# A change to a kernel

A Trainium2 kernel in Tile for eight cores. Each change is traced through the code before it is run; then its result is given, and at the end why.

## The inputs

From the reference program:

~~~python
kernel_name = 'mk_conv_preact_d2_conv_nchw48_2c24cf'
~~~

The reference program's inputs, by name, type and shape, before any split over the cores:

~~~text
x: bfloat16 [2, 48, 512, 512]
L0_conv_qkv_w: bfloat16 [144, 48, 1, 1]
L0_conv_dw_w: bfloat16 [144, 1, 3, 3]
L0_conv_proj_w: bfloat16 [48, 48, 1, 1]
L0_conv_temperature: bfloat16 [8, 1, 1]
L1_conv_down_w: bfloat16 [48, 48, 5]
L1_conv_down_b: bfloat16 [48]
L1_conv_right_w: bfloat16 [48, 48, 5]
L1_conv_right_b: bfloat16 [48]
L1_conv_left_w: bfloat16 [48, 48, 5]
L1_conv_left_b: bfloat16 [48]
~~~

## The kernel

This version passes the check below. Parts that the changes do not touch are left out, as marked.

~~~python
import numpy as np
from concourse import mybir, bass
from concourse.libnrt import PhysicalAddress, get_dma_mask_from_physical, logical_to_physical_core_id
from concourse.kernels.custom_comms.mesh import tile_mesh_allgather_device, tile_mesh_alltoall_device
BF = mybir.dt.bfloat16
F32 = mybir.dt.float32
ALU = mybir.AluOpType
ACTF = mybir.ActivationFunctionType
AX = mybir.AxisListType
GROUPS = [list(range(8))]
W = 16
NR = 64
def input_shard_spec():
    return {}
def _bf(a):
    import ml_dtypes
    return np.ascontiguousarray(a).astype(ml_dtypes.bfloat16)
def _consts(nc):
    c = {}
    sel = np.zeros((9, 64, 100), np.float32)
    for ni in range(2):
        for nj in range(2):
# ... lines 23 to 50 left out
    c["i96f"] = nc.inline_tensor(np.eye(96, dtype=np.float32), name="c_i96f")
    c["i96"] = nc.inline_tensor(_bf(np.eye(128)[:, :96]), name="c_i96")
    ones = np.ones((34, 514), np.float32)
    ones[:, 0] = 0
# ... lines 55 to 57 left out
    for cp in range(2):
        for rp in range(2):
            for ch in range(48):
                st[cp * 48 + ch, cp, rp, rp * 48 + ch] = 1
    c["st"] = nc.inline_tensor(_bf(st), name="c_st")
    mk = np.ones((8, 128, 4), np.float32)
    mk[0, :, 0] = 0
    mk[7, :, 1] = 0
    mk[:, :, 2] = 1 - mk[:, :, 1]
    c["mk"] = nc.inline_tensor(mk, name="c_mk")
    return c
def _phys(arm, rank):
    base = arm.logical - arm.logical % 8
    return logical_to_physical_core_id(base + rank, arm.node_id_4, trn_type="TRN2")
def _engines(src, dst, n):
    m = get_dma_mask_from_physical(src, dst)
    es = [e for e in range(16) if m >> e & 1]
    assert len(es) >= n
    return sum(1 << e for e in es[:n])
def _pass(cc, k):
    return cc.remote_sem_update_broadcast(cc.sems[k]).ins.remote_sem_inc()
def _ring_send(tc, cc, plans):
    for arm in tc.SwitchCoreId([mybir.EngineType.Pool], n=512):
        r = arm.logical % 8
        for dst, src, shift, sem, n in plans:
            pd = _phys(arm, (r + shift) % 8)
            pa = PhysicalAddress.from_phys(pd)
            cc.remote_dma(dst, src, remote_sem=sem, pid=pa.pnc, routing_id=pa.rid,
                          dma_engine_mask=_engines(arm.pa.phys, pd, n))
def _rsqrt_affine(nc, pool, s, eps, P, ab, tag):
    t = pool.tile([P, 2], F32, name="rs_" + tag)
    nc.vector.tensor_tensor(out=t[:, 0:1], in0=s[:, 0:1], in1=s[:, 0:1], op=ALU.mult)
    nc.vector.tensor_tensor(out=t[:, 1:2], in0=s[:, 1:2], in1=t[:, 0:1], op=ALU.subtract)
    nc.vector.tensor_scalar(out=t[:, 1:2], in0=t[:, 1:2], scalar1=0.0, scalar2=eps, op0=ALU.max, op1=ALU.add)
    nc.scalar.activation(out=t[:, 0:1], in_=t[:, 1:2], func=ACTF.Sqrt)
    nc.vector.reciprocal(out=ab[:, 0:1], in_=t[:, 0:1])
    nc.vector.scalar_tensor_tensor(out=ab[:, 1:2], in0=s[:, 0:1], scalar=-1.0, in1=ab[:, 0:1],
                                   op0=ALU.mult, op1=ALU.mult)
def _stats_gather(tc, pool, raw, P, tag):
    nc = tc.nc
    mine = pool.tile([128, 2], F32, name="sm_" + tag)
    every = pool.tile([128, 8, 2], F32, name="se_" + tag)
    nc.vector.memset(mine[:], 0.0)
    nc.vector.tensor_copy(out=mine[0:P, 0:1], in_=raw[0:P, 0:1])
    nc.vector.scalar_tensor_tensor(out=mine[0:P, 1:2], in0=raw[0:P, 0:1], scalar=raw[0:P, 0:1], in1=raw[0:P, 1:2],
                                   op0=ALU.mult, op1=ALU.add)
    tile_mesh_allgather_device(tc, every[:], mine[:], "R p f -> S p R f", replica_groups=GROUPS)
    return every
def _stats_reduce(tc, pool, pp, every, mavg, PO, tag):
    nc = tc.nc
    ps = pp.tile([128, 512], F32, name="ps")
    K = mavg.shape[0]
    nc.tensor.matmul(ps[0:PO, 0:16], lhsT=mavg[:], rhs=every[0:K].rearrange("p r k -> p (r k)"), start=True, stop=True)
    s = pool.tile([PO, 2], F32, name="ss_" + tag)
    nc.vector.tensor_reduce(out=s[:], in_=ps[0:PO, 0:16].rearrange("p (r k) -> p k r", k=2), axis=AX.X, op=ALU.add)
    return s
KB_X, KB_Y, KB_BAND, KB_XP, KB_QK, KB_VST, KB_SQ = 0, 35072, 71936, 90368, 103168, 115456, 121600
KB_H4, KB_U, KB_XC, KB_SM = 133888, 150272, 175360, 191744
KB_A = (0, 41280)
KB_W = (82560, 99072)
KB_SB, KB_O1, KB_DP = 115584, 156544, 199552
NA = 160
def kernel(tc, ins, outs):
    nc = tc.nc
    out = outs[0]
    C = _consts(nc)
    pid = nc.partition_id()
    spid = nc.sync.partition_id()
    E = {"C": C, "pid": pid, "spid": spid, "sent": 0, "out": out}
    E["gath"] = [[nc.dram_tensor(f"gath{b}{a}", [2, 48, 64, 512], BF) for a in range(4)] for b in range(2)]
    E["x1d"] = nc.dram_tensor("x1d", [2, 96, NR, 256], BF)
    E["hrd"] = [nc.dram_tensor(f"hrd{b}", [96, W, 256], BF) for b in range(2)]
    E["vd"] = nc.dram_tensor("vd", [2, 2, 24, 16, 4, 512], BF)
    E["od"] = nc.dram_tensor("od", [2, 48, 16, 2048], BF)
    E["xts"] = [nc.dram_tensor(f"xts{b}", [8, 96, 32 * 64], BF) for b in range(2)]
    E["xtr"] = [nc.dram_tensor(f"xtr{b}", [8, 96, 32 * 64], BF) for b in range(2)]
    with tc.sbuf_pool(name="const", bufs=1) as cp, tc.sbuf_pool(name="arena", bufs=1) as ar, \
            tc.psum_pool(name="pp", bufs=6) as pp, tc.psum_pool(name="pg", bufs=1) as pg:
        E.update(cp=cp, ar=ar, pp=pp, pg=pg)
        mk = cp.tile([128, 4], F32, name="mk")
        E["mk"] = mk
        xp0 = _load_x(tc, ins, 0, E, KB_X)
        nc.scalar.dma_start(out=mk[:], in_=C["mk"][bass.ds(pid, 1)].rearrange("o p f -> (o p) f"))
        _mask_x(tc, E, xp0)
        _setup_a(tc, ins, E)
        raw = _bn(tc, E, xp0, 0, 113)
        _run(raw, 32)
        w1 = [_gn1(tc, E, next(raw), 0)]
        _setup_b(tc, ins, E)
        ET = mybir.EngineType
        with tc.manual_schedule(engines={ET.PE, ET.Activation, ET.DVE, ET.Pool}):
            g = _conv(tc, E, 0, xp0, w1[0], lambda pr: _reload_x(tc, ins, 1, E, xp0, pr))
            _run(g, 22)
            xs1 = _load_s(tc, ins, 1, E, KB_H4)
            _setup_c(tc, ins, E)
            _run(g, 22)
            raw = _bn(tc, E, xs1, 1, 112)
            _merge(g, 44, raw, 32)
            stat = _gn1(tc, E, next(raw), 1, True)
            _run(g, 22)
            w1.append(stat())
            _setup_e(tc, ins, E)
            _run(g, 22)
            _setup_d(tc, ins, E)
            _masked(tc, E)
            _run(g)
            g2 = _conv(tc, E, 1, xp0, w1[1], None)
            _run(g2, 12)
            _run(g)
            p = _post(tc, ins, E, 0)
            _run(p, 1)
            g = g2
            _run(g, 48)
            _merge(g, 100, p, PN)
            _run(g)
            _run(g)
            q = _post(tc, ins, E, 1)
            _run(q, 1)
            g0 = _l1(tc, E, 0)
            _run(g0, 32)
            _run(p)
            _merge(g0, 60, q, 156, True)
            _run(q)
            _run(q)
            _race(E, g0, _l1(tc, E, 1), 4.0, 0.0)
PN = 150
def _race(E, g0, g1, r0, r1):
    t, ready, gens, held = 0.0, [r0, r1], [g0, g1], [False, False]
    while gens[0] or gens[1]:
        live = [b for b in range(2) if gens[b]]
        now = [b for b in live if ready[b] <= t and not (held[b] and E["sent"] < 2)]
        if not now:
            t = min(ready[b] for b in live if ready[b] > t)
            continue
        b = now[0]
        v = next(gens[b], "end")
        if v == "tail":
            held[b], v = True, 0.0
        if v == "end":
            gens[b] = None
            continue
        ready[b] = max(t + 0.66, t + (v or 0.0))
        t += 0.45 if v is None else 0.0
def _run(g, n=1 << 30):
    for _ in range(n):
        v = next(g, g)
        if v is g or v == "tail":
            return False
    return True
def _merge(a, na, b, nb, short=False):
    done, live = 0, True
    for k in range(1, na + 1):
        if short and not live:
            return
        _run(a, 1)
        while live and done * na < k * nb:
            done += 1
            live = _run(b, 1)
def _ld(E, nc, shape, dt, src, name, pool=None, eng=None, **kw):
    t = (pool or E["cp"]).tile(shape, dt, name=name, **kw)
    (eng or nc.sync).dma_start(out=t[:], in_=src)
    return t
def _load_x(tc, ins, b, E, off):
    nc = tc.nc
    x, pid, C = ins["x"], E["pid"], E["C"]
    t = E["ar"].tile([113, 34, 514], BF, name="xpad", offset=off)
    r0 = pid * 64
    q = nc.sync
    for k in range(2):
        q.dma_start(out=t[0:48, 1 + 16 * k:17 + 16 * k, 1:513], in_=x[b, :, bass.ds(r0 + 16 * k, 16), :])
        q.dma_start(out=t[64:112, 1 + 16 * k:17 + 16 * k, 1:513], in_=x[b, :, bass.ds(r0 + 32 + 16 * k, 16), :])
    q.dma_start(out=t[49:64, 0:32, 1:513], in_=x[b, 0:15, 0:32, :])
    q.dma_start(out=t[49:64, 32:34, 1:513], in_=x[b, 0:15, 0:2, :])
    q.dma_start(out=t[48:49, :, :], in_=C["ones"][:].unsqueeze(0))
    q.dma_start(out=t[112:113, :, :], in_=C["ones"][:].unsqueeze(0))
    q.dma_start(out=t[0:48, 0:1, 1:513], in_=x[b, :, bass.ds((pid * 64 + 511) % 512, 1), :])
    q.dma_start(out=t[64:112, 33:34, 1:513], in_=x[b, :, bass.ds((pid * 64 + 64) % 512, 1), :])
    q.dma_start(out=t[0:48, 33:34, 1:513], in_=x[b, :, bass.ds(r0 + 32, 1), :])
    q.dma_start(out=t[64:112, 0:1, 1:513], in_=x[b, :, bass.ds(r0 + 31, 1), :])
    return t
def _reload_x(tc, ins, b, E, t, pr):
    nc = tc.nc
    x, pid = ins["x"], E["pid"]
    r0 = pid * 64
    q = nc.sync
    a, n = ((1, 7), (8, 8), (16, 8), (24, 10))[pr]
    m = n - (pr == 3)
    q.dma_start(out=t[0:48, a:a + n, 1:513], in_=x[b, :, bass.ds(r0 + a - 1, n), :])
    q.dma_start(out=t[64:112, a:a + m, 1:513], in_=x[b, :, bass.ds(r0 + 31 + a, m), :])
    if pr == 0:
        q.dma_start(out=t[0:48, 0:1, 1:513], in_=x[b, :, bass.ds((pid * 64 + 511) % 512, 1), :])
        q.dma_start(out=t[64:112, 0:1, 1:513], in_=x[b, :, bass.ds(r0 + 31, 1), :])
        nc.vector.tensor_scalar(out=t[0:49, 0, :], in0=t[0:49, 0, :], scalar1=E["mk"][0:49, 0:1], scalar2=None, op0=ALU.mult)
    if pr == 3:
        q.dma_start(out=t[64:112, 33:34, 1:513], in_=x[b, :, bass.ds((pid * 64 + 64) % 512, 1), :])
        nc.vector.tensor_scalar(out=t[64:113, 33, :], in0=t[64:113, 33, :], scalar1=E["mk"][64:113, 1:2], scalar2=None,
                                op0=ALU.mult)
def _mask_x(tc, E, t):
    nc, mk = tc.nc, E["mk"]
    for c in (0, 513):
        nc.gpsimd.memset(t[0:113, :, c:c + 1], 0.0)
    nc.vector.tensor_scalar(out=t[0:49, 0, :], in0=t[0:49, 0, :], scalar1=mk[0:49, 0:1], scalar2=None, op0=ALU.mult)
    nc.vector.tensor_scalar(out=t[64:113, 33, :], in0=t[64:113, 33, :], scalar1=mk[64:113, 1:2], scalar2=None, op0=ALU.mult)
def _load_s(tc, ins, b, E, off):
    nc = tc.nc
    x, pid = ins["x"], E["pid"]
    t = E["ar"].tile([112, 32, 512], BF, name="xs1", offset=off)
    nc.sync.dma_start(out=t[0:48], in_=x[b, :, bass.ds(pid * 64, 32), :])
    nc.sync.dma_start(out=t[64:112], in_=x[b, :, bass.ds(pid * 64 + 32, 32), :])
    nc.sync.dma_start(out=t[48:64], in_=x[b, 0:16, 0:32, :])
    return t
def _bn(tc, E, t, b, P):
    nc = tc.nc
    bs = E["cp"].tile([P, 32, 6], F32, name="bs")
    for k in range(32):
        nc.vector.bn_stats(out=bs[:, k, :], in_=t[:, 1 + k, 1:513] if P == 113 else t[:, k, :])
        yield
    raw = E["cp"].tile([P, 2], F32, name=f"raw{b}")
    nc.vector.bn_aggr(out=raw[:], in_=bs[:].rearrange("p a s -> p (a s)"))
    yield raw
def _setup_a(tc, ins, E):
    nc = tc.nc
    C, cp = E["C"], E["cp"]
    q = nc.scalar
    E["m1"] = _ld(E, nc, [128, 48], F32, C["m1"][:], "m1", eng=q)
    wt = cp.tile([48, 144], BF, name="wt")
    E["wtf"] = cp.tile([48, 144], F32, name="wtf")
    q.dma_start(out=wt[:], in_=ins["L0_conv_qkv_w"][:].rearrange("o c a b -> c (o a b)"))
    nc.vector.tensor_copy(out=E["wtf"][:], in_=wt[:])
    E["el"] = _ld(E, nc, [48, 113], F32, C["el"][:], "el", eng=q)
    E["oh"] = _ld(E, nc, [48, 113], F32, C["oh"][:], "oh", eng=q)
def _gn1(tc, E, raw, b, split=False):
    nc = tc.nc
    cp, pp = E["cp"], E["pp"]
    every = _stats_gather(tc, cp, raw, 112, f"g1{b}")
    def finish():
        return _gn1_finish(tc, E, every, b)
    return finish if split else finish()
def _gn1_finish(tc, E, every, b):
    nc = tc.nc
    cp, pp = E["cp"], E["pp"]
    s1 = _stats_reduce(tc, cp, pp, every, E["m1"], 48, f"g1{b}")
    ab = cp.tile([48, 2], F32, name="ab1")
    _rsqrt_affine(nc, cp, s1, 1e-5, 48, ab, "g1")
    L = cp.tile([48, 113], F32, name="L")
    nc.vector.tensor_scalar(out=L[:], in0=E["el"][:], scalar1=ab[:, 0:1], scalar2=None, op0=ALU.mult)
    nc.vector.scalar_tensor_tensor(out=L[:], in0=E["oh"][:], scalar=ab[:, 1:2], in1=L[:], op0=ALU.mult, op1=ALU.add)
    ps = pp.tile([128, 512], F32, name="ps")
    nc.tensor.matmul(ps[0:113, 0:144], lhsT=L[:], rhs=E["wtf"][:], start=True, stop=True)
    w1 = cp.tile([113, 144], BF, name=f"w1{b}")
    nc.vector.tensor_copy(out=w1[:], in_=ps[0:113, 0:144])
    return w1
def _setup_b(tc, ins, E):
    nc = tc.nc
    C, cp, ar, pp = E["C"], E["cp"], E["ar"], E["pp"]
    q = nc.scalar
    dwt = cp.tile([9, 144], BF, name="dwt")
    q.dma_start(out=dwt[:], in_=ins["L0_conv_dw_w"][:].rearrange("o a h w -> (a h w) o"))
    band = ar.tile([100, 144, 64], BF, name="band", offset=KB_BAND)
    sel = _ld(E, nc, [9, 64, 100], BF, C["sel"][:], "sel", pool=ar, offset=KB_Y, eng=q)
    for o0 in range(0, 64, 3):
        n = min(3, 64 - o0)
        ps = pp.tile([128, 512], F32, name="ps")
        for j in range(n):
            nc.tensor.matmul(ps[0:100, j * 144:(j + 1) * 144], lhsT=sel[:, o0 + j, :], rhs=dwt[:], start=True, stop=True)
        dst = band[:, :, o0:o0 + n].rearrange("k c o -> k o c")
        srcp = ps[0:100, 0:144 * n].rearrange("k (o c) -> k o c", o=n)
        if (o0 // 3) % 3 == 0:
            nc.vector.tensor_copy(out=dst, in_=srcp)
        else:
            nc.scalar.copy(out=dst, in_=srcp)
    E["band"] = band
    E["onesb"] = cp.tile([128, 1], BF, name="onesb")
    nc.gpsimd.memset(E["onesb"][:], 1.0)
def _setup_c(tc, ins, E):
    nc = tc.nc
    C, cp, ar, pp = E["C"], E["cp"], E["ar"], E["pp"]
    q = nc.sync
    E["i96"] = _ld(E, nc, [128, 96], BF, C["i96"][:], "i96", eng=q)
    E["st"] = _ld(E, nc, [128, 2, 2, 96], BF, C["st"][:], "st", eng=q)
    E["m2"] = _ld(E, nc, [96, 96], F32, C["m2"][:], "m2", eng=q)
    E["i96f"] = _ld(E, nc, [96, 96], F32, C["i96f"][:], "i96f", eng=q)
    pw = cp.tile([128, 96], BF, name="pw")
    nc.gpsimd.memset(pw[:], 0.0)
    for h in range(2):
        q.dma_start(out=pw[48 * h:48 * h + 48, 48 * h:48 * h + 48],
                    in_=ins["L0_conv_proj_w"][:].rearrange("o c a b -> c (o a b)"))
    E["pw"] = pw
    E["onesf"] = cp.tile([96, 96], F32, name="onesf")
    nc.gpsimd.memset(E["onesf"][:], 1.0)
    tmpb = cp.tile([96, 8], BF, name="tmpb")
    q.dma_start(out=tmpb[:], in_=ins["L0_conv_temperature"][:].rearrange("h a b -> (a b) h").broadcast_to([96, 8]))
    E["temp"] = cp.tile([96, 8], F32, name="temp")
    nc.gpsimd.tensor_copy(out=E["temp"][:], in_=tmpb[:])
    E["lw"], E["bias"], E["bt"], E["wl"] = [], [], [], []
    for n, nm in enumerate(("down", "right", "left")):
        bt = cp.tile([96, 1], BF, name="bb_" + nm)
        for h in range(2):
            q.dma_start(out=bt[48 * h:48 * h + 48, :], in_=ins[f"L1_conv_{nm}_b"][:].unsqueeze(1))
        E["bt"].append(bt)
        wl = ar.tile([48, 48, 7], BF, name=f"wl{n}", offset=KB_SM + 672 * n)
        nc.gpsimd.memset(wl[:], 0.0)
        q.dma_start(out=wl[:, :, 1:6], in_=ins[f"L1_conv_{nm}_w"][:])
        E["wl"].append(wl)
    E["ab2"] = [cp.tile([96, 2], F32, name=f"ab2_{b}") for b in range(2)]
def _setup_d(tc, ins, E):
    nc, ar = tc.nc, E["ar"]
    E["h4"] = ar.tile([128, 4, 2048], BF, name="h4", offset=KB_H4)
    E["xc"] = ar.tile([128, 2, 8, 2, 256], BF, name="xc", offset=KB_XC)
    for t in (E["h4"][96:128].rearrange("p a f -> p (a f)"), E["xc"][96:128].rearrange("p a b c f -> p (a b c f)")):
        nc.sync.dma_start(out=t, in_=ins["x"][0, 0:32, 0:16, :].rearrange("c h w -> c (h w)"))
def _setup_e(tc, ins, E):
    nc = tc.nc
    cp, ar, pp = E["cp"], E["ar"], E["pp"]
    q = nc.sync
    for n, nm in enumerate(("down", "right", "left")):
        bf = cp.tile([96, 1], F32, name="bf_" + nm)
        nc.vector.tensor_copy(out=bf[:], in_=E["bt"][n][:])
        E["bias"].append(bf)
        lw = cp.tile([128, 3, 96], BF, name="lw_" + nm)
        nc.gpsimd.memset(lw[96:128], 0.0)
        wl = E["wl"][n]
        mt = ar.tile([48, 3, 2, 2, 48], BF, name=f"mt{n}", offset=KB_SM + 2048 + 1152 * n)
        for po in range(2):
            nc.vector.tensor_copy(out=mt[:, :, po].rearrange("o d a c -> o c d a"),
                                  in_=wl[:, :, 1 - po:7 - po].rearrange("o c (d a) -> o c d a", a=2))
        ps = pp.tile([128, 512], F32, name="ps")
        for d in range(3):
            for po in range(2):
                nc.tensor.matmul(ps[0:96, (d * 2 + po) * 48:(d * 2 + po + 1) * 48],
                                 lhsT=mt[:, d, po].rearrange("o a c -> o (a c)"), rhs=E["i96"][0:48, 0:48],
                                 start=True, stop=True)
        nc.vector.tensor_copy(out=lw[0:96].rearrange("p d o -> p (d o)"), in_=ps[0:96, 0:288])
        E["lw"].append(lw)
class _Ev:
    def __init__(self, nc, pat):
        self.nc, self.pat, self.k = nc, pat, 0
    def __call__(self, dst, src):
        c = self.pat[self.k % len(self.pat)]
        self.k += 1
        if c == "D":
            self.nc.vector.tensor_copy(out=dst, in_=src)
        else:
            self.nc.scalar.copy(out=dst, in_=src)
def _conv(tc, E, b, xpad, w1, reload):
    nc = tc.nc
    ar, pp, pg = E["ar"], E["pp"], E["pg"]
    xap = xpad[:]
    G = []
    def gslot(h):
        gA, gB = G
        return gA[:, h * 96:(h + 1) * 96] if h < 5 else gB[:, (h - 5) * 96:(h - 4) * 96]
    ev = _Ev(nc, "DADADADAA")
    band, vd = E["band"], E["vd"]
    sqs, xps = {}, {}
    def im2col(pr, half):
        xp = ar.tile([113, 32, 100], BF, name="xp", bufs=2, offset=KB_XP)
        src = bass.AP(tensor=xap.tensor, offset=xap.offset + 8 * pr * 514 + 8 * 32 * half,
                      ap=[xap.ap[0], [8, 32], [514, 10], [1, 10]])
        nc.vector.tensor_copy(out=xp[:].rearrange("p j (r s) -> p j r s", s=10), in_=src)
        xps[pr, half] = xp
    def fold(pr):
        if pr >= 0:
            s = sqs[pr]
            nc.vector.tensor_tensor(out=s[:, 0:2], in0=s[:, 0:2], in1=s[:, 2:4], op=ALU.add)
            nc.vector.tensor_tensor(out=s[:, 0], in0=s[:, 0], in1=s[:, 1], op=ALU.add)
    def norms(pr):
        if pr < 0:
            return
        s = sqs[pr]
        for h in range(16):
            nc.tensor.matmul(G[1][:, 288 + h:289 + h], lhsT=s[:, 0, 6 * h:6 * h + 6, :].rearrange("p c i -> p (c i)"),
                             rhs=E["onesb"][:], start=False, stop=pr == 3 and h == 15)
    im2col(0, 0)
    im2col(0, 1)
    for pr in range(4):
        y = ar.tile([100, 128, 144], BF, name="y", offset=KB_Y)
        for half in range(2):
            xp = xps[pr, half]
            for j0 in range(0, 32, 3):
                n = min(3, 32 - j0)
                ps = [pp.tile([128, 512], F32, name="ps") for _ in range(2)]
                for j in range(n):
# ... lines 441 to 447 left out
        qk = ar.tile([128, 4, 96, 16], BF, name="qk", offset=KB_QK)
        for c0 in range(0, 96, 8):
            ps = pp.tile([128, 512], F32, name="ps")
# ... lines 451 to 461 left out
        vst = ar.tile([128, 24, 128], BF, name="vst", offset=KB_VST)
        for k0 in range(0, 24, 4):
            ps = pp.tile([128, 512], F32, name="ps")
# ... lines 465 to 476 left out
        if pr == 0:
            G.extend(pg.tile([96, 512], F32, name=nm) for nm in ("gA", "gB"))
            E["g"] = tuple(G)
        norms(pr - 1)
        sq = ar.tile([128, 4, 96, 16], BF, name="sq", offset=KB_SQ)
# ... lines 482 to 495 left out
def _post(tc, ins, E, b):
    nc = tc.nc
    cp, ar, pp = E["cp"], E["ar"], E["pp"]
    x, pid = ins["x"], E["pid"]
    gA, gB = E["g"]
    gm = ar.tile([96, 784], F32, name="gm", offset=KB_SM)
    nc.vector.tensor_copy(out=gm[:, 0:480], in_=gA[:, 0:480])
    nc.scalar.copy(out=gm[:, 480:784], in_=gB[:, 0:304])
    ge = ar.tile([96, 8, 784], F32, name="ge", offset=KB_U)
    tile_mesh_allgather_device(tc, ge[:], gm[:], "R p f -> S p R f", replica_groups=GROUPS)
    yield
    gs = ar.tile([96, 784], F32, name="gs", offset=KB_SM + 3136)
    nc.vector.tensor_reduce(out=gs[:], in_=ge[:].rearrange("p r f -> p f r"), axis=AX.X, op=ALU.add)
    yield
    rn = cp.tile([96, 16], F32, name="rn")
# ... lines 511 to 515 left out
    dk = ar.tile([96, 8, 96], F32, name="dk", offset=KB_SM)
# ... lines 517 to 519 left out
    for _ in range(10):
        yield
    for k in range(2):
        ps = pp.tile([128, 512], F32, name="ps")
# ... lines 524 to 528 left out
    mx = cp.tile([96, 8], F32, name="mx")
# ... lines 530 to 534 left out
    sm = cp.tile([96, 8], F32, name="smx")
    nc.vector.tensor_reduce(out=sm[:], in_=lg, axis=AX.X, op=ALU.add)
    nc.vector.reciprocal(out=sm[:], in_=sm[:])
    at = ar.tile([96, 8, 96], BF, name="at", offset=KB_SM)
    nc.vector.tensor_tensor(out=at[:], in0=lg, in1=sm[:].unsqueeze(2).broadcast_to([96, 8, 96]), op=ALU.mult)
    att = ar.tile([128, 8, 96], BF, name="att", offset=KB_SM + 6272)
    for _ in range(8):
        yield
    nc.vector.memset(att[96:128], 0.0)
    for k in range(2):
        ps = pp.tile([128, 512], F32, name="ps")
        for j in range(4):
            nc.tensor.matmul(ps[0:96, j * 96:(j + 1) * 96], lhsT=at[:, 4 * k + j, :], rhs=E["i96"][0:96], start=True, stop=True)
# ... lines 548 to 553 left out
    for h in range(8):
        vh, oh_ = h4[:, h % 2], h4[0:96, 2 + h % 2]
        nc.sync.dma_start(out=vh[0:96], in_=vd[b, h // 4, (h % 4) * 6:(h % 4) * 6 + 6].rearrange("k i n f -> (k i) (n f)"))
        for n in range(4):
            ps = pp.tile([128, 512], F32, name="ps")
            nc.tensor.matmul(ps[0:96, :], lhsT=att[:, h, :], rhs=vh[:, 512 * n:512 * n + 512], start=True, stop=True)
            ev(oh_[:, 512 * n:512 * n + 512], ps[0:96, :])
            yield
        nc.gpsimd.dma_start(out=od[b, 6 * h:6 * h + 6].rearrange("c i f -> (c i) f"), in_=oh_)
    for _ in range(8):
        yield
    bs2 = cp.tile([96, 32, 6], F32, name="bs")
    x1v = E["x1d"][b].rearrange("p (k s) f -> p k s f", s=8)
    xtv = E["xts"][b][:].rearrange("s p (a k t) -> a p s k t", a=4, k=8)
    nbs = 0
    for i2 in range(2):
        for ni in range(2):
# ... lines 571 to 573 left out
            for ip in range(2):
                i = 2 * i2 + ip
                xr = ar.tile([96, 8, 512], BF, name="xr", bufs=2, offset=KB_U)
                xsrc = x[b].rearrange("c (k s) w -> c k s w", s=8)[:, bass.ds(pid * 8, 8), 4 * ni + i, :]
                nc.sync.dma_start(out=xr[0:48], in_=xsrc)
                nc.sync.dma_start(out=xr[48:96, :, 0:511], in_=xsrc[:, :, 1:512])
                xra = xr[:]
                for j2 in range(2):
                    kp = (i2 * 8 + ni * 4 + ip * 2 + j2) % 8
                    pt = h4[:, kp // 2, 1024 * (kp % 2):1024 * (kp % 2) + 1024]
                    for jp in range(2):
                        nc.sync.dma_start(out=pt[48 * jp:48 * jp + 48],
                                          in_=od[b, :, i * 4 + j2 * 2 + jp, ni * 1024:(ni + 1) * 1024])
                    for nj in range(2):
                        rhs = bass.AP(tensor=xra.tensor, offset=xra.offset + 4 * nj + 2 * j2,
                                      ap=[xra.ap[0], [512, 4], [2048, 2], [8, 64]])
                        dst = bass.AP(tensor=xca.tensor, offset=xca.offset + ip * 256 + 2 * nj + j2,
                                      ap=[xca.ap[0], [512, 4], [2048, 2], [4, 64]])
                        ps = pp.tile([128, 512], F32, name="ps")
                        nc.tensor.matmul(ps[0:96, :], lhsT=E["pw"][:], rhs=pt[:, 512 * nj:512 * nj + 512],
                                         start=True, stop=nj == 1)
                        srcp = ps[0:96, :].rearrange("p (a g w) -> p a g w", a=4, g=2)
                        if nj == 0:
                            nc.tensor.matmul(ps[0:96, :], lhsT=E["i96"][0:96], rhs=rhs, start=False, stop=True)
                            nc.scalar.copy(out=dst, in_=srcp)
                        else:
                            nc.vector.tensor_tensor(out=dst, in0=srcp, in1=rhs, op=ALU.add)
                        yield
            nc.gpsimd.dma_start(out=x1v[:, :, 4 * ni + 2 * i2:4 * ni + 2 * i2 + 2, :], in_=xc[0:96])
            xt = ar.tile([96, 8, 8, 64], BF, name="xt", offset=KB_U + 16384)
            for k in range(0, 8, 2):
                for cpar in range(2):
                    ps = pp.tile([128, 512], F32, name="ps")
                    for rp in range(2):
                        nc.tensor.matmul(ps[0:96, :], lhsT=E["st"][:, cpar, rp, :], rhs=xc[:, k:k + 2, rp, :],
                                         start=rp == 0, stop=rp == 1)
                    dst = xt[:, :, k:k + 2, :].rearrange("p s q (w t) -> p q s w t", t=2)[:, :, :, :, cpar]
                    srcp = ps[0:96, :].rearrange("p (q s w) -> p q s w", q=2, s=8)
                    for qq in range(2):
                        ev(dst[:, qq], srcp[:, qq])
                    nc.vector.bn_stats(out=bs2[:, nbs, :], in_=xc[0:96, k + cpar].rearrange("p a f -> p (a f)"))
                    nbs += 1
                    yield
            nc.gpsimd.dma_start(out=xtv[a], in_=xt[:])
    raw2 = cp.tile([96, 2], F32, name="raw2")
    nc.vector.bn_aggr(out=raw2[:], in_=bs2[:].rearrange("p a s -> p (a s)"))
    every = _stats_gather(tc, cp, raw2, 96, f"g2{b}")
    for _ in range(36 if b else 16):
        yield
    s2 = _stats_reduce(tc, cp, pp, every, E["m2"], 96, f"g2{b}")
    _rsqrt_affine(nc, cp, s2, 1e-5, 96, E["ab2"][b], "g2")
    hrd = E["hrd"][b]
    with tc.collective(replica_groups=GROUPS, shared_outs=[hrd[:]], sems=2) as cc:
        ps_ = _pass(cc, 1)
        _ring_send(tc, cc, [(hrd[:], E["x1d"][b, :, 64 - W:64, :], 1, cc.sems[0], 8)])
        cc.wait_inc(cc.sems[0], 8, acquire=[hrd[:]])
        cc.wait_inc(cc.sems[1], ps_, acquire=[hrd[:]])
    yield "tail"
    tile_mesh_alltoall_device(tc, E["xtr"][b][:].rearrange("s p f -> (s p f)"), E["xts"][b][:].rearrange("s p f -> (s p f)"),
                              "R (S c) -> S (R c)", replica_groups=GROUPS)
def _masked(tc, E):
    nc = tc.nc
    E["lwm"], E["bm"] = [], []
    mk = E["mk"]
    for n, col in ((0, 0), (0, 1), (1, 0), (2, 1)):
        t = E["cp"].tile([128, 3, 96], BF, name=f"lwm{n}{col}")
        nc.gpsimd.tensor_scalar(out=t[:], in0=E["lw"][n][:], scalar1=mk[:, col:col + 1], scalar2=None, op0=ALU.mult)
        u = E["cp"].tile([96, 1], F32, name=f"bm{n}{col}")
        nc.gpsimd.tensor_tensor(out=u[:], in0=E["bias"][n][:], in1=mk[0:96, col:col + 1], op=ALU.mult)
        E["lwm"].append(t)
        E["bm"].append(u)
def _l1(tc, E, b):
    nc = tc.nc
    ar, pp = E["ar"], E["pp"]
    lw, bias, lwm, bm, mk = E["lw"], E["bias"], E["lwm"], E["bm"], E["mk"]
    ab2, x1d, i96 = E["ab2"][b], E["x1d"], E["i96"]
    def step(wt, bi, state, outap, inap):
        pa = pp.tile([128, 512], F32, name="ps")
        pb = pp.tile([128, 512], F32, name="ps")
        nb = 256 - NA
        for d in range(3):
            nc.tensor.matmul(pa[0:96, 0:NA], lhsT=wt[:, d, :], rhs=state(d, NA), start=d == 0, stop=d == 2)
        nc.vector.scalar_tensor_tensor(out=outap(0, NA, 96), in0=pa[0:96, 0:NA], scalar=bi[:, 0:1], in1=inap(0, NA, 96),
                                       op0=ALU.add, op1=ALU.add)
        nc.tensor.matmul(pb[0:96, 0:nb], lhsT=i96[:], rhs=inap(NA, nb, 128), start=True, stop=False)
        for d in range(3):
            nc.tensor.matmul(pb[0:96, 0:nb], lhsT=wt[:, d, :], rhs=state(NA + d, nb), start=False, stop=d == 2)
        nc.scalar.activation(out=outap(NA, nb, 96), in_=pb[0:96, 0:nb], func=ACTF.Identity, bias=bi[:, 0:1], scale=1.0)
    def row(t, r):
        return lambda o, n: t[:, r, o:o + n]
    def rowx(t, r):
        return lambda o, n, p: t[0:p, r, 1 + o:1 + o + n]
    def col(t, r):
        return lambda o, n: t[:, o:o + n, r]
    def colx(t, r):
        return lambda o, n, p: t[0:p, 1 + o:1 + o + n, r]
    def pad(t, n):
        v = t[96:128].rearrange("p a f -> p (a f)") if len(t.shape) == 3 else t[96:128]
        for o in range(0, n, 16384):
            m = min(16384, n - o)
            nc.sync.dma_start(out=v[:, o:o + m], in_=x1d[b, 0:32].rearrange("p a f -> p (a f)")[:, 0:m])
    aff = dict(scalar1=ab2[:, 0:1], scalar2=ab2[:, 1:2], op0=ALU.mult, op1=ALU.add)
    WU = ar.tile([128, W, 258], BF, name=f"WU{b}", offset=KB_W[b])
    pad(WU, W * 258)
    nc.vector.memset(WU[0:96, :, 0:1], 0.0)
    nc.vector.memset(WU[0:96, :, 257:258], 0.0)
    nc.sync.dma_start(out=WU[0:96, :, 1:257], in_=E["hrd"][b][:])
    A = ar.tile([128, 258 * 80], BF, name=f"A{b}", offset=KB_A[b])
    S = A[:, 0:65 * 258].rearrange("p (r f) -> p r f", f=258)
    V = A[:].rearrange("p (q t) -> p q t", t=80)
    nc.vector.memset(S[0:96, :, 0:1], 0.0)
    nc.vector.memset(S[0:96, :, 257:258], 0.0)
    for k in range(4):
        nc.sync.dma_start(out=S[0:96, 1 + 16 * k:17 + 16 * k, 1:257], in_=x1d[b, :, 16 * k:16 * k + 16, :])
    pad(A, 258 * 80)
    if b:
        yield 30.0
    nc.vector.tensor_scalar(out=WU[0:96, :, 1:257], in0=WU[0:96, :, 1:257], **aff)
    def affine(k):
        r = 1 + 8 * k
        nc.vector.tensor_scalar(out=S[0:96, r:r + 8, 1:257], in0=S[0:96, r:r + 8, 1:257], **aff)
    for t in range(1, W):
        step(lw[0], bias[0], row(WU, t - 1), rowx(WU, t), rowx(WU, t))
        if t % 2 == 0 or t == 15:
            affine(t // 2 - 1 if t % 2 == 0 else 7)
        yield
    step(lwm[0], bm[0], row(WU, W - 1), rowx(S, 1), rowx(S, 1))
    yield
    EU = ar.tile([128, W, 258], BF, name=f"EU{b}", offset=KB_W[b] + 8256)
    DP = ar.tile([128, 258], BF, name=f"DP{b}", offset=KB_DP + 544 * b)
    pad(EU, W * 258)
    pad(DP, 258)
    for t in range(1, 64):
        step(lw[0], bias[0], row(S, t), rowx(S, t + 1), rowx(S, t + 1))
        if t == W:
            with tc.collective(replica_groups=GROUPS, shared_outs=[EU[0:96]], sems=2) as cc:
                ps_ = _pass(cc, 1)
                _ring_send(tc, cc, [(EU[0:96], S[0:96, 1:1 + W, :], -1, cc.sems[0], 8)])
# ... lines 712 to 714 left out
    t1 = ar.tile([96, 256], BF, name=f"t1{b}", offset=KB_W[b])
    DQ = ar.tile([96, 258], BF, name=f"DQ{b}", offset=KB_W[b] + 1024)
    nc.scalar.copy(out=DQ[:], in_=S[0:96, 64, :])
    nc.vector.tensor_scalar(out=t1[:], in0=S[0:96, 64, 1:257], scalar1=mk[0:96, 2:3], scalar2=None, op0=ALU.mult)
    nc.vector.scalar_tensor_tensor(out=S[0:96, 63, 1:257], in0=S[0:96, 63, 1:257], scalar=mk[0:96, 1:2], in1=t1[:],
                                   op0=ALU.mult, op1=ALU.add)
    for t in range(W - 2, -1, -1):
        step(lw[0], bias[0], row(EU, t + 1), rowx(EU, t), rowx(EU, t))
        yield
    with tc.collective(replica_groups=GROUPS, shared_outs=[DP[0:96]], sems=2) as cc:
        ps_ = _pass(cc, 1)
        _ring_send(tc, cc, [(DP[0:96], DQ[:], 1, cc.sems[0], 8)])
        cc.wait_inc(cc.sems[0], 8, acquire=[DP[0:96]])
        cc.wait_inc(cc.sems[1], ps_, acquire=[DP[0:96]])
    SB = ar.tile([96, 8, 32, 80], BF, name="SB", offset=KB_SB)
    nc.gpsimd.memset(SB[:, 0, :, 0:16], 0.0)
    ev = _Ev(nc, "AD")
    def turn(q, cpar):
        ps = pp.tile([128, 512], F32, name="ps")
        for rp in range(2):
            nc.tensor.matmul(ps[0:96, :], lhsT=E["st"][:, cpar, rp, :],
                             rhs=S[:, 2 * q + rp:2 * q + rp + 3:2, 1:257], start=rp == 0, stop=rp == 1)
        dst = SB[:, :, q:q + 2, 16:80].rearrange("p s q (w t) -> p q s w t", t=2)[:, :, :, :, cpar]
        srcp = ps[0:96, :].rearrange("p (q s w) -> p q s w", q=2, s=8)
        for qq in range(2):
            ev(dst[:, qq], srcp[:, qq])
        if cpar:
            nc.gpsimd.tensor_copy(out=SB[:, 1:8, q:q + 2, 0:16], in_=SB[:, 0:7, q:q + 2, 64:80])
# ... lines 743 to 756 left out
    for t in range(1, 80):
        wt, bi = (lwm[2], bm[2]) if t == 16 else (lw[1], bias[1])
        step(wt, bi, col(V, t - 1), colx(V, t), colx(V, t))
        if t == 1:
            RS = ar.tile([96, W, 258], BF, name=f"RS{b}", offset=KB_W[b])
# ... lines 762 to 772 left out
    O = ar.tile([96, 4, 64, 64], BF, name=f"O{b}", offset=KB_SB if b else KB_O1)
# ... lines 774 to 790 left out
    for a0 in range(0, 4, 2):
        gath = E["gath"][b][a0:a0 + 2]
        with tc.collective(replica_groups=GROUPS, shared_outs=[g[:] for g in gath], sems=2) as cc:
            ps_ = _pass(cc, 1)
            for arm in tc.SwitchCoreId([mybir.EngineType.Pool], n=512):
# ... lines 796 to 803 left out
                if r == 0:
                    tot = sum(bin(get_dma_mask_from_physical(_phys(arm, k), pd)).count("1") for k in range(8))
                    cc.wait_inc(cc.sems[0], 4 * tot, acquire=[g[:] for g in gath])
            cc.wait_inc(cc.sems[1], ps_, acquire=[g[:] for g in gath])
        with tc.If(E["spid"] == 0):
            for a in range(2):
# ... lines 810 to 813 left out
~~~

## The check

Each version is built for the chip and then run in the instruction-level simulator with its race detector on. The run must end, and the outputs must be finite and agree with the reference within bounds. A version can fail by a data race, a semaphore race, a deadlock, NaN or inf, wrong values, a read of memory that it has not written, or a refusal by the build. The simulator fills memory that was never written with NaN and refuses most reads of bytes that still belong to an earlier tile. Tile gives a tile its slot at its first write; tiles of one tag take their slots in the order in which the code first writes them, while other ready work may be reordered; a deadlock over slots is found when the kernel is built.

## Change 1, to the kernel above

~~~diff
--- before.py
+++ after.py
@@ -117,6 +117,7 @@
 KB_W = (82560, 99072)
 KB_SB, KB_O1, KB_DP = 115584, 156544, 199552
 NA = 160
+LIMIT = 2.0 ** (-8 * 12 / W) * 0.96
 def kernel(tc, ins, outs):
     nc = tc.nc
     out = outs[0]
@@ -136,6 +137,8 @@
         E.update(cp=cp, ar=ar, pp=pp, pg=pg)
         mk = cp.tile([128, 4], F32, name="mk")
         E["mk"] = mk
+        E["cb"] = cp.tile([25, 3], F32, name="cb")
+        _run(_bound(tc, E, _bound_load(tc, ins, E, ("down", "right"), 0), 2, 0))
         xp0 = _load_x(tc, ins, 0, E, KB_X)
         nc.scalar.dma_start(out=mk[:], in_=C["mk"][bass.ds(pid, 1)].rearrange("o p f -> (o p) f"))
         _mask_x(tc, E, xp0)
@@ -146,6 +149,8 @@
         _setup_b(tc, ins, E)
         ET = mybir.EngineType
         with tc.manual_schedule(engines={ET.PE, ET.Activation, ET.DVE, ET.Pool}):
+            _run(_bound(tc, E, _bound_load(tc, ins, E, ("left",), 2), 1, 2))
+            _verdict(tc, E)
             g = _conv(tc, E, 0, xp0, w1[0], lambda pr: _reload_x(tc, ins, 1, E, xp0, pr))
             _run(g, 22)
             xs1 = _load_s(tc, ins, 1, E, KB_H4)
@@ -180,6 +185,9 @@
             _run(q)
             _run(q)
             _race(E, g0, _l1(tc, E, 1), 4.0, 0.0)
+        slow = nc.values_load(E["slow"][:], min_val=0, max_val=1)
+        with tc.If(slow == 1):
+            _exact(tc, E)
 PN = 150
 def _race(E, g0, g1, r0, r1):
     t, ready, gens, held = 0.0, [r0, r1], [g0, g1], [False, False]
@@ -275,6 +283,142 @@
     raw = E["cp"].tile([P, 2], F32, name=f"raw{b}")
     nc.vector.bn_aggr(out=raw[:], in_=bs[:].rearrange("p a s -> p (a s)"))
     yield raw
+def _bound_load(tc, ins, E, names, k):
+    nc, ar = tc.nc, E["ar"]
+    o = KB_QK
+    wn = ar.tile([112, 48, 5], BF, name=f"wn{k}", offset=o)
+    wd = ar.tile([112, 5, 112], BF, name=f"wd{k}", offset=o + 480)
+    wp = ar.tile([112, 13, 48], BF, name=f"wp{k}", offset=o + 1600)
+    gd = ar.tile([112, 9, 112], BF, name=f"gd{k}", offset=o + 2848)
+    gp = ar.tile([112, 25, 48], BF, name=f"gp{k}", offset=o + 4864)
+    hp = ar.tile([112, 33, 48], BF, name=f"hp{k}", offset=o + 7264)
+    g3 = ar.tile([112, 25, 48], BF, name=f"g3{k}", offset=o + 10432)
+    for t in (wn, wd, gd, wp, gp, hp):
+        nc.gpsimd.memset(t[:], 0.0)
+    for n, nm in enumerate(names):
+        nc.scalar.dma_start(out=wn[64 * n:64 * n + 48], in_=ins[f"L1_conv_{nm}_w"][:])
+    return wn, wd, wp, gd, gp, hp, g3
+def _bound(tc, E, T, n, k):
+    nc, pp = tc.nc, E["pp"]
+    wn, wd, wp, gd, gp, hp, g3 = T
+    for j in range(n):
+        r = slice(64 * j, 64 * j + 48)
+        nc.scalar.copy(out=wd[r, :, r], in_=wn[r].rearrange("o c k -> o k c"))
+    nc.scalar.copy(out=wp[:, 4:9, :], in_=wn[:].rearrange("o c k -> o k c"))
+    yield
+    def product(left, right, nl, nr):
+        nt = nr
+        for t0 in range(0, nt, 10):
+            m = min(10, nt - t0)
+            ps = pp.tile([128, 512], F32, name="ps")
+            for i in range(nl):
+                nc.tensor.matmul(ps[0:112, 0:48 * m], lhsT=left[:, i, :],
+                                 rhs=right[:, i + t0:i + t0 + m, :].rearrange("p t c -> p (t c)"),
+                                 start=i == 0, stop=i == nl - 1)
+            yield t0, m, ps[:, 0:48 * m].rearrange("p (t c) -> p t c", c=48)
+    for t0, m, v in product(wd, wp, 5, 9):
+        for j in range(n):
+            r = slice(64 * j, 64 * j + 48)
+            nc.scalar.copy(out=gd[r, :, r], in_=v[r])
+        nc.scalar.copy(out=gp[:, 8:17, :], in_=v[0:112])
+        yield
+    for t0, m, v in product(gd, gp, 9, 17):
+        nc.scalar.copy(out=hp[:, 8 + t0:8 + t0 + m, :], in_=v[0:112])
+        yield
+    for t0, m, v in product(gd, hp, 9, 25):
+        nc.scalar.copy(out=g3[:, t0:t0 + m, :], in_=v[0:112])
+        yield
+    ps = pp.tile([128, 512], F32, name="ps")
+    for j in range(n):
+        r = slice(64 * j, 64 * j + 48)
+        for c in range(48):
+            nc.tensor.matmul(ps[0:25, 25 * j:25 * j + 25], lhsT=g3[r, :, c], rhs=g3[r, :, c], start=c == 0, stop=c == 47)
+    ca = E["ar"].tile([25, 50], F32, name="ca", offset=KB_SM + 5600)
+    nc.scalar.activation(out=ca[:, 0:25 * n], in_=ps[0:25, 0:25 * n], func=ACTF.Abs)
+    nc.vector.tensor_reduce(out=E["cb"][:, k:k + n], in_=ca[:, 0:25 * n].rearrange("p (j c) -> p j c", c=25), axis=AX.X,
+                            op=ALU.add)
+    yield
+def _verdict(tc, E):
+    nc, pp, cp = tc.nc, E["pp"], E["cp"]
+    one = E["ar"].tile([25, 96], F32, name="one25", offset=KB_SM + 5824)
+    nc.gpsimd.memset(one[:], 1.0)
+    ps = pp.tile([128, 512], F32, name="ps")
+    nc.tensor.matmul(ps[0:96, 0:3], lhsT=one[:], rhs=E["cb"][:], start=True, stop=True)
+    v = cp.tile([96, 3], F32, name="v3")
+    nc.vector.tensor_scalar(out=v[:], in0=ps[0:96, 0:3], scalar1=LIMIT, scalar2=None, op0=ALU.is_le)
+    f = E["fast"] = cp.tile([96, 1], F32, name="fast")
+    nc.vector.tensor_reduce(out=f[:], in_=v[:], axis=AX.X, op=ALU.min)
+    u = cp.tile([1, 1], F32, name="slowf")
+    nc.vector.tensor_scalar(out=u[:], in0=f[0:1], scalar1=-1.0, scalar2=1.0, op0=ALU.mult, op1=ALU.add)
+    nc.vector.scalar_tensor_tensor(out=u[:], in0=E["mk"][0:1, 0:1], scalar=1.0, in1=u[:], op0=ALU.is_lt, op1=ALU.mult)
+    E["slow"] = cp.tile([1, 1], mybir.dt.int32, name="slow")
+    nc.vector.tensor_copy(out=E["slow"][:], in_=u[:])
+def _exact(tc, E):
+    nc, ar, pp = tc.nc, E["ar"], E["pp"]
+    N = 7
+    DD = nc.dram_tensor("slow_d", [48, 513, 512], BF)
+    UD = nc.dram_tensor("slow_u", [48, 512, 512], BF)
+    RD = nc.dram_tensor("slow_r", [48, 512, 512], BF)
+    XD = nc.dram_tensor("slow_x", [48, 512, 512], BF)
+    cr = ar.tile([48, 516], BF, name="s_cr", offset=0)
+    XB = ar.tile([48, N, 512], BF, name="s_x", offset=1056)
+    RB = ar.tile([48, N, 516], BF, name="s_r", offset=8256)
+    XC = ar.tile([48, 512, N], BF, name="s_xc", offset=15520)
+    CB = ar.tile([48, 516, N], BF, name="s_c", offset=22720)
+    OC = ar.tile([48, 512, N], BF, name="s_o", offset=29984)
+    for t in (cr, RB, CB):
+        nc.vector.memset(t[:], 0.0)
+    def conv(n, state, out, inp):
+        w = E["lw"][n]
+        taps = (w[0:48, 0, 0:48], w[0:48, 1, 48:96], w[0:48, 1, 0:48], w[0:48, 2, 48:96], w[0:48, 2, 0:48])
+        ps = pp.tile([128, 512], F32, name="ps")
+        for d in range(5):
+            nc.tensor.matmul(ps[0:48, :], lhsT=taps[d], rhs=state(d), start=d == 0, stop=d == 4)
+        nc.vector.scalar_tensor_tensor(out=out, in0=ps[0:48, :], scalar=E["bias"][n][0:48, 0:1], in1=inp,
+                                       op0=ALU.add, op1=ALU.add)
+    def block(n, buf, inp, order, cols):
+        row = (lambda j, a, m: buf[:, a:a + m, j]) if cols else (lambda j, a, m: buf[:, j, a:a + m])
+        for k, j in enumerate(order):
+            conv(n, (lambda d: cr[:, d:d + 512]) if k == 0 else (lambda d, p=order[k - 1]: row(p, d, 512)),
+                 row(j, 2, 512), inp[:, :, j] if cols else inp[:, j, :])
+        nc.vector.tensor_copy(out=cr[:, 2:514], in_=row(order[-1], 2, 512))
+    up, down = list(range(N)), list(range(N - 1, -1, -1))
+    for b in range(2):
+        xv = XD[:].rearrange("c (m a t) w -> a t c m w", a=4, t=2)
+        for a in range(4):
+            for rp in range(2):
+                nc.sync.dma_start(out=xv[a, rp], in_=E["gath"][b][a][rp])
+        aff = dict(scalar1=E["ab2"][b][0:48, 0:1], scalar2=E["ab2"][b][0:48, 1:2], op0=ALU.mult, op1=ALU.add)
+        nc.sync.dma_start(out=XB[:, 0, :], in_=XD[:, 0, :])
+        nc.vector.tensor_scalar(out=cr[:, 2:514], in0=XB[:, 0, :], **aff)
+        nc.sync.dma_start(out=DD[:, 1, :], in_=cr[:, 2:514])
+        with tc.For_i(0, 73, 1) as i:
+            nc.sync.dma_start(out=XB[:], in_=XD[:, bass.ds(1 + i * N, N), :])
+            nc.vector.tensor_scalar(out=XB[:], in0=XB[:], **aff)
+            block(0, RB, XB, up, False)
+            nc.sync.dma_start(out=DD[:, bass.ds(2 + i * N, N), :], in_=RB[:, :, 2:514])
+        nc.sync.dma_start(out=DD[:, 0, :], in_=cr[:, 2:514])
+        nc.sync.dma_start(out=UD[:, 511, :], in_=cr[:, 2:514])
+        with tc.For_i(0, 73, 1) as i:
+            nc.sync.dma_start(out=XB[:], in_=DD[:, bass.ds(504 - i * N, N), :])
+            block(0, RB, XB, down, False)
+            nc.sync.dma_start(out=UD[:, bass.ds(504 - i * N, N), :], in_=RB[:, :, 2:514])
+        nc.sync.dma_start(out=XC[:, :, 0:1], in_=UD[:, :, 0:1])
+        nc.vector.tensor_copy(out=cr[:, 2:514], in_=XC[:, :, 0])
+        with tc.For_i(0, 73, 1) as i:
+            nc.sync.dma_start(out=XC[:], in_=UD[:, :, bass.ds(1 + i * N, N)])
+            block(1, CB, XC, up, True)
+            nc.vector.tensor_copy(out=OC[:], in_=CB[:, 2:514, :])
+            nc.sync.dma_start(out=RD[:, :, bass.ds(1 + i * N, N)], in_=OC[:])
+        nc.sync.dma_start(out=OC[:, :, 0:1], in_=XD[:, :, 511:512])
+        nc.vector.tensor_tensor(out=OC[:, :, 1], in0=OC[:, :, 0], in1=cr[:, 2:514], op=ALU.add)
+        nc.sync.dma_start(out=E["out"][b, :, :, 511:512], in_=OC[:, :, 1:2])
+        with tc.For_i(0, 73, 1) as i:
+            nc.sync.dma_start(out=XC[:], in_=RD[:, :, bass.ds(504 - i * N, N)])
+            nc.sync.dma_start(out=OC[:], in_=XD[:, :, bass.ds(504 - i * N, N)])
+            block(2, CB, XC, down, True)
+            nc.vector.tensor_tensor(out=OC[:], in0=OC[:], in1=CB[:, 2:514, :], op=ALU.add)
+            nc.sync.dma_start(out=E["out"][b, :, :, bass.ds(504 - i * N, N)], in_=OC[:])
 def _setup_a(tc, ins, E):
     nc = tc.nc
     C, cp = E["C"], E["cp"]
@@ -360,6 +504,7 @@
         q.dma_start(out=wl[:, :, 1:6], in_=ins[f"L1_conv_{nm}_w"][:])
         E["wl"].append(wl)
     E["ab2"] = [cp.tile([96, 2], F32, name=f"ab2_{b}") for b in range(2)]
+    E["af2"] = [cp.tile([96, 2], F32, name=f"af2_{b}") for b in range(2)]
 def _setup_d(tc, ins, E):
     nc, ar = tc.nc, E["ar"]
     E["h4"] = ar.tile([128, 4, 2048], BF, name="h4", offset=KB_H4)
@@ -622,6 +767,7 @@
         yield
     s2 = _stats_reduce(tc, cp, pp, every, E["m2"], 96, f"g2{b}")
     _rsqrt_affine(nc, cp, s2, 1e-5, 96, E["ab2"][b], "g2")
+    nc.vector.tensor_scalar(out=E["af2"][b][:], in0=E["ab2"][b][:], scalar1=E["fast"][:, 0:1], scalar2=None, op0=ALU.mult)
     hrd = E["hrd"][b]
     with tc.collective(replica_groups=GROUPS, shared_outs=[hrd[:]], sems=2) as cc:
         ps_ = _pass(cc, 1)
@@ -633,20 +779,25 @@
                               "R (S c) -> S (R c)", replica_groups=GROUPS)
 def _masked(tc, E):
     nc = tc.nc
-    E["lwm"], E["bm"] = [], []
+    E["lwm"], E["bm"], E["bs"] = [], [], []
+    for n in range(3):
+        u = E["cp"].tile([96, 1], F32, name=f"bs{n}")
+        nc.gpsimd.tensor_tensor(out=u[:], in0=E["bias"][n][:], in1=E["fast"][:], op=ALU.mult)
+        E["bs"].append(u)
     mk = E["mk"]
     for n, col in ((0, 0), (0, 1), (1, 0), (2, 1)):
         t = E["cp"].tile([128, 3, 96], BF, name=f"lwm{n}{col}")
         nc.gpsimd.tensor_scalar(out=t[:], in0=E["lw"][n][:], scalar1=mk[:, col:col + 1], scalar2=None, op0=ALU.mult)
         u = E["cp"].tile([96, 1], F32, name=f"bm{n}{col}")
         nc.gpsimd.tensor_tensor(out=u[:], in0=E["bias"][n][:], in1=mk[0:96, col:col + 1], op=ALU.mult)
+        nc.gpsimd.tensor_tensor(out=u[:], in0=u[:], in1=E["fast"][:], op=ALU.mult)
         E["lwm"].append(t)
         E["bm"].append(u)
 def _l1(tc, E, b):
     nc = tc.nc
     ar, pp = E["ar"], E["pp"]
-    lw, bias, lwm, bm, mk = E["lw"], E["bias"], E["lwm"], E["bm"], E["mk"]
-    ab2, x1d, i96 = E["ab2"][b], E["x1d"], E["i96"]
+    lw, bias, lwm, bm, mk = E["lw"], E["bs"], E["lwm"], E["bm"], E["mk"]
+    ab2, x1d, i96 = E["af2"][b], E["x1d"], E["i96"]
     def step(wt, bi, state, outap, inap):
         pa = pp.tile([128, 512], F32, name="ps")
         pb = pp.tile([128, 512], F32, name="ps")
~~~

### Trace

1. Hunks in order.
 - `LIMIT`: a Python constant, 2^-6 × 0.96 = 0.015.
 - `kernel`, top: `cb` [25,3] F32 in `cp`; a bound run for "down" and "right" before `_load_x`.
 - `manual_schedule`: a bound run for "left" and `_verdict`, before `_conv`.
 - `kernel`, tail: `values_load` of `slow`, then `tc.If(slow == 1)` around `_exact`.
 - New functions: `_bound_load` (arena tiles from KB_QK), `_bound` (PSUM tag "ps", `ca`), `_verdict` (`one25`, "ps", `v3`, `fast`, `slowf`, `slow`), `_exact` (four DRAM tensors, arena tiles from 0).
 - `_setup_c`: `af2`. `_post`: writes `af2`. `_masked`: `bs0..2`, and `bm` multiplied by `fast`. `_l1`: reads `bs` and `af2`.

2. Arena ranges of the bound. KB_QK = 103168. Bytes: wn 480, wd 1120 (ends 1600), wp 1248 (2848), gd 2016 (4864), gp 2400 (7264), hp 3168 (10432), g3 2400 (12832). The end is 116000, inside qk and the start of vst. Neither qk nor vst is written before `_conv`, and `_conv` follows both runs. xpad ends at 34952, sel lies at 35072..47872, band ends at 90368. `ca` takes 197344..197544, and `one25` takes 197568..197952, above mt2, which ends at KB_SM+5504. Tile orders successive tiles in one range, so this closes.

3. Is every slice of the products written and in range? First product: nl=5, nr=9, t0=0, m=9; the last slice is i=4, 4:13 of wp's 13. Second: nr=17, t0=0 m=10 and t0=10 m=7; the last slice is 18:25 of gp's 25. Third: t0=0,10,20 with m=10,10,5; the last slice is 28:33 of hp's 33. g3 gets 0:10, 10:20, 20:25, so all 25. hp writes 8:18 and 18:25. All six padded tiles are memset first. Rows 48:64 come out zero because wd's and gd's columns there are zero, and for "left" rows 64:112 are zero too. N is at most 480 columns, inside one bank. Closed.

4. The Gram block:
 `ps = pp.tile([128, 512], F32, name="ps")`, `for j in range(n)`, `r = slice(64 * j, 64 * j + 48)`, `nc.tensor.matmul(ps[0:25, 25 * j:25 * j + 25], lhsT=g3[r, :, c], rhs=g3[r, :, c], start=c == 0, stop=c == 47)`.
 In the first call n=2. For j=0, c=0..47: operands on SBUF partitions 0..47, output partitions 0..24, columns 0..24. For j=1, c=0..47: operands on partitions 64..111, output partitions 0..24, columns 25..49 of the same `ps`. `ps` is one 2 KiB bank, and both outputs lie in quadrant 0 of it.

5. Do the flags spoil j=0? At j=1, c=0 `start` clears the bits of the whole bank and quadrant, but group j=0 ended at c=47 and its data stays. Nothing accumulates into columns 0..24 afterwards. Values close.

6. Can the two groups meet in the bank? The row position follows the start partition: j=0 sits at array row 0, j=1 at array row 64. With K=48, each fits a 64-row tile, so these are different row tiles. The Trainium skill (PSUM page) states that different row tiles cannot access the same PSUM bank at the same time, that the ISA does not restrict it, and that two such TensorE writes into one bank × quadrant raise the collision error. At 25 columns each, this is beyond the four-column size at which the error was measured. The TensorE page adds that matmuls in distinct row groups run concurrently, starting about 4 ns apart.

7. What separates matmul (j=0, c=47) from (j=1, c=0)? They are adjacent on PE with no instruction between them. Both read g3, already complete, so neither waits on anything new. Both write one tile, and for two TensorE instructions Tile gives queue order only, which does not suffice across row tiles. The single `ps` serves both j, so no second bank helps. In-order completion does not keep their write streams apart. This one stands: a bank conflict at that transition, in the very first bound run.

8. Do the other new matmuls do this? The products use K=112 from partition 0. The "left" run has n=1, only row 0. `_verdict` has K=25 from 0. `_exact` uses `w[0:48, ...]`, from 0. The printed matmuls of the rest also start at partition 0; lines of `_conv` and `_post` are left out. The Gram loop is the only one seen with two row tiles in a bank.

9. Flags and scalars. `cb` columns 0:2 come from k=0, n=2 and column 2 from k=2, n=1, before `_verdict` reads `E["cb"]`. `mk` is loaded before `_verdict`. `fast` is written on 96 partitions before `_masked` and `_post`. `bs` and `bm` are [96,1] F32 on Pool, SBUF only. `Abs` reads PSUM on ScalarE, and `tensor_reduce` reads SBUF. The Pool pair writing and then scaling `bm` keeps each core on its own partitions, and Tile supplies waits. Legal.

10. SBUF space. The arena ends at KB_DP+544+516 = 200612, or 200640 rounded to 32. The Trainium skill gives about 208 KiB usable, leaving about 12,200. Printed `cp` tiles, rounded to 32: through `bs` 2816; the statistics, `L`, `w1`, `dwt` and `onesb` bring it to 4864; the `_setup_c` tiles (`ab2` included) to 7392; `bf` and lw to 9216; the small `_post` tiles to 9376; lwm and bm to 11808. Ten new tiles at 32 add 320, giving 12128. It fits by less than 100 bytes on the printed lines; any `cp` tile in left-out lines is not counted.

11. `_exact`. Tiles end at 29984 + 7168 = 37152. Loops: 73 × 7 = 511; XD's last slice is 505..511, DD's write 506..512 of 513, reverse slices from 504 down to 0. Taps: lw columns and parity give taps 0..4 in order (2d + a − po = 0,1,2,3,4). It runs only on the core with mk = 0, and only if a bound exceeds 0.015. With `fast` = 1, `af2` and `bs` equal the old values. Whether the drawn weights meet the bound is not shown; the shortened 16-row halo of the passing kernel suggests strong decay. No earlier failure here.

12. Weighing. Space is tight but fits as printed, and indices and flags close. The Gram loop puts row tiles 0 and 64 back to back into one bank and quadrant, on every core, early in the run, whatever the weights. Residual doubt lies in whether the two streams truly overlap as the simulator models them. The forecast is a PSUM bank conflict.

Verdict before the run: it fails with a data race (chance of passing: 36 in 100).

### Result

The version failed with a data race.

~~~text
concourse.bass_interp.WorkerRaceCondition: Worker process crashed during simulation: 1 (exit code 1), 2 (exit code 1), 3 (exit code 1), 4 (exit code 1), 5 (exit code 1), 6 (exit code 1), 7 (exit code 1), 8 (exit code 1)
Worker 1 raised bass_rust.PsumBankConflict: PSUM bank conflict (core 0): PE WRITE(ps_199) and the earlier PE WRITE(ps_199) both use PSUM bank 0, partitions 0-31, and nothing orders them: the earlier instruction is PE instruction #196 and engine PE is only synchronized with PE instructions through #100. PSUM collision: two Tensor Engine matmuls from different row tiles (stationary operands at SBUF partitions 0 and 64, tiling mode 64x32) write the same PSUM bank quadrant (partitions 0-24 and 0-24) without ordering. The PE array runs different row tiles of one tiling mode concurrently; on trn2 th [cut]
Prior Instruction I-247 :  PE Matmult out=[dt.float32@ps_199_set:[[512, 25], [1, 25]]] in=[dt.bfloat16@g30_123_set+47:[[1200, 48], [48, 25]], dt.bfloat16@g30_123_set+47:[[1200, 48], [48, 25]]] start_tensor_calc=False stop_tensor_calc=True tile_size=(64, 32) tile_position=(0, 0) ldweights=False  layer=timed_kernel
Current Instruction I-248 :  PE Matmult out=[dt.float32@ps_199_set+25:[[512, 25], [1, 25]]] in=[dt.bfloat16@g30_123_set+76800:[[1200, 48], [48, 25]], dt.bfloat16@g30_123_set+76800:[[1200, 48], [48, 25]]] start_tensor_calc=True stop_tensor_calc=False tile_size=(64, 32) tile_position=(64, 0) ldweights=False  layer=timed_kernel
Prior Instruction Traceback:
File "kernel.py", line 141, in kernel
_run(_bound(tc, E, _bound_load(tc, ins, E, ("down", "right"), 0), 2, 0))
File "kernel.py", line 211, in _run
v = next(g, g)
File "kernel.py", line 335, in _bound
nc.tensor.matmul(ps[0:25, 25 * j:25 * j + 25], lhsT=g3[r, :, c], rhs=g3[r, :, c], start=c == 0, stop=c == 47)
~~~

## Trying a fix

Steps 4 to 7 found this. I-247 is j=0, c=47 and I-248 is j=1, c=0; both write `ps_199`, bank 0, from row tiles 0 and 64, and PE is synchronized only through #100. A repair is a separate PSUM tile for each `j`. The message is cut.

~~~diff
--- before.py
+++ after.py
@@ -329,11 +329,11 @@
         nc.scalar.copy(out=g3[:, t0:t0 + m, :], in_=v[0:112])
         yield
-    ps = pp.tile([128, 512], F32, name="ps")
+    ca = E["ar"].tile([25, 50], F32, name="ca", offset=KB_SM + 5600)
     for j in range(n):
         r = slice(64 * j, 64 * j + 48)
+        ps = pp.tile([128, 512], F32, name="ps")
         for c in range(48):
-            nc.tensor.matmul(ps[0:25, 25 * j:25 * j + 25], lhsT=g3[r, :, c], rhs=g3[r, :, c], start=c == 0, stop=c == 47)
-    ca = E["ar"].tile([25, 50], F32, name="ca", offset=KB_SM + 5600)
-    nc.scalar.activation(out=ca[:, 0:25 * n], in_=ps[0:25, 0:25 * n], func=ACTF.Abs)
+            nc.tensor.matmul(ps[0:25, 0:25], lhsT=g3[r, :, c], rhs=g3[r, :, c], start=c == 0, stop=c == 47)
+        nc.scalar.activation(out=ca[:, 25 * j:25 * j + 25], in_=ps[0:25, 0:25], func=ACTF.Abs)
     nc.vector.tensor_reduce(out=E["cb"][:, k:k + n], in_=ca[:, 0:25 * n].rearrange("p (j c) -> p j c", c=25), axis=AX.X,
                             op=ALU.add)
~~~

Each row tile now writes its own `ps`, and a reused bank waits for the `Abs` that read it, so the two groups no longer meet. The values in `ca` stay the same. The first run takes eight `ps` tiles over six slots, each read before its slot returns, and no SBUF is added. The remaining risk is a second fault hidden by the early stop: the few spare bytes of `cp` space, the `If` with `_exact`, or the bound on the weights. Chance of passing: 77 in 100.

The patched version passed the check.

The run confirms the repair in the simulator; the patched version was not run on a chip. The patch cures the fault: the two row tiles write separate live PSUM tiles, with no added wait between them. It keeps all of the change and costs one more `ps` tile and a second `Abs` in the first run; the pool still has six slots. A separate tile is not the only repair: an ordering that makes the second group wait until the first has completed would serve too. The printed lines show no other place to mend.

## Why change 1 failed

The rule that decides is the one on the Trainium skill's PSUM page: different row tiles must not write one PSUM bank quadrant at once, and software must order them. Before the change, the printed matmuls all started at partition 0, so queue order was enough. A chip would be harmed too: the skill measured error 1004 for such writes at 4 or more fp32 columns, and these write 25.

The trace in hindsight. The forecast was right. Steps 4, 6 and 7 decided it and hold: one `ps`, two row tiles, and nothing between the last matmul of j=0 and the first of j=1.

Steps 8 and 10 excepted left-out lines, and step 11 left open whether the drawn weights meet the bound. The patched version keeps the same `cp` tiles and passed, so the space doubt is settled. The pass does not tell whether `_exact` ran. No second fault showed.

To carry over. When a loop feeds matmuls from SBUF partition slices such as 0 and 64 with fewer than 128 rows, work out the row tile and tiling mode of each, and check that matmuls of different row tiles of one tiling mode with only queue order between them do not write one PSUM bank quadrant, even at disjoint columns. Give each row tile its own PSUM tile, or order the writes by a wait.
